# Per-sample selected residual layers, masked score pooling, and a normalised adapter

A Trainium2 kernel in raw Bass, and a series of changes to it. Each change is traced through the code, then its result is given.

The kernel runs eight batches through a four-stage software pipeline: layer 0 with its scores, masked softmax pooling with the layer 2 matmuls, the layer 2 residual with the adapter, and layer norm with the store. Each engine has its own program made of an unrolled prologue, one unrolled step, a two-trip loop of two steps, one more step and a tail. Most SBUF buffers come in pairs chosen by the batch's parity, and eight PSUM banks are shared by name among the stages. TensorE does the matmuls and transposes, VectorE and ScalarE evacuate PSUM, GpSimd chooses masks and adds the residual after the layer norm, and SP issues the loads and stores. Only counted semaphores order one engine behind another, and a reload of a buffer waits for the readers of the batch two earlier.

## The inputs

The reference program's inputs, by name, type and shape:

~~~text
x: float32 [8, 256, 256]
itok_B_0_63: int32 [8]
itok_B_0_2: int32 [8]
itok_B_0_7: int32 [8]
itok_B_0_6: int32 [8]
L0_cond_W: float32 [64, 256, 256]
L0_cond_b: float32 [64, 256]
L1_cond_W1: float32 [256, 64]
L1_cond_b1: float32 [64]
L1_cond_v: float32 [64]
L2_cond_weight: float32 [8, 256, 256]
L2_cond_bias: float32 [8, 256]
L3_cond_down_w: float32 [8, 256, 128]
L3_cond_down_b: float32 [8, 128]
L3_cond_up_w: float32 [8, 128, 256]
L3_cond_up_b: float32 [8, 256]
L3_cond_ln_g: float32 [8, 256]
L3_cond_ln_b: float32 [8, 256]
~~~

## The kernel

This version passes the check below.

~~~python
from contextlib import ExitStack
import concourse.bass as bass
from concourse import mybir
F32 = mybir.dt.float32
I32 = mybir.dt.int32
ALU = mybir.AluOpType
ACT = mybir.ActivationFunctionType
AX = mybir.AxisListType
P = 128
BATCHES, SEQ, DIM = 8, 256, 256
CH = DIM // P
TB = SEQ // P
ATT = 64
BOT = 128
NTYPES = 3
ROW = CH * DIM
W0_COLS = ROW + CH
W2_COLS = ROW + CH
W3_COLS = CH * BOT + DIM + 1 + 3 * CH
MASK_COLS = P + 2 * TB
MASKED = 1e30
HUGE = 3e38
EPS = 1e-5
WARMUP = 3
STAGES = 4
STEPS = BATCHES + STAGES - 1
LOOP_FROM, LOOP_TO = 3, 7
def build(nc, xT, w0, w1, b1, v, w2, w3, ids, out):
    with ExitStack() as ctx:
        def sb(name, shape, dt=F32):
            return ctx.enter_context(nc.sbuf_tensor(name, shape, dt))
        def pair(name, shape, dt=F32):
            return [sb(f"{name}{i}", shape, dt) for i in range(2)]
        def bank(name):
            return ctx.enter_context(nc.psum_tensor(name, [P, 512], F32))
        def sem(name):
            return ctx.enter_context(nc.semaphore(name))
        ident = sb("ident", [P, P])
        ones = sb("ones", [P, P])
        masks = sb("masks", [P, NTYPES, MASK_COLS])
        half_neg = sb("half_neg", [P, TB])
        w1_sb = sb("w1_sb", [P, CH, ATT])
        b1_sb = sb("b1_sb", [P, ATT])
        v_sb = sb("v_sb", [P, ATT])
        ids_sb = sb("ids_sb", [1, 4 * BATCHES], I32)
        x0_fm = pair("x0_fm", [P, CH, SEQ])
        w0_sb = pair("w0_sb", [P, W0_COLS])
        w2_sb = pair("w2_sb", [P, W2_COLS])
        w3_sb = pair("w3_sb", [P, W3_COLS])
        x1_fm = pair("x1_fm", [P, CH, SEQ])
        x1_tm = pair("x1_tm", [P, TB, DIM])
        pre = pair("pre", [P, TB, ATT])
        att = pair("att", [P, TB, ATT])
        attv = pair("attv", [P, TB, ATT])
        nscore = pair("nscore", [P, TB])
        mask_b = pair("mask_b", [P, MASK_COLS])
        rcount = pair("rcount", [P, TB])
        nbmax = pair("nbmax", [P, TB])
        nbmax_o = pair("nbmax_o", [P, TB])
        dkey = pair("dkey", [P, TB])
        nmasked = pair("nmasked", [P, TB, P])
        nmax = pair("nmax", [P, TB])
        dother = pair("dother", [P, TB])
        prob = pair("prob", [P, TB, P])
        psum_row = pair("psum_row", [P, TB])
        wother = pair("wother", [P, TB])
        rowsum = pair("rowsum", [P, TB])
        rsum = pair("rsum", [P, TB])
        rdenom = pair("rdenom", [P, TB])
        wother_n = pair("wother_n", [P, TB])
        prob_n = pair("prob_n", [P, TB, P])
        prob_t = pair("prob_t", [P, TB, P + 4])
        wother_all = pair("wother_all", [P, SEQ])
        x2_fm = pair("x2_fm", [P, CH, SEQ])
        x3_fm = pair("x3_fm", [P, CH, SEQ])
        z_fm = pair("z_fm", [P, SEQ])
        y_fm = pair("y_fm", [P, CH, SEQ])
        stats = pair("stats", [P, TB, 6])
        meanvar = pair("meanvar", [P, TB, 2])
        veps = pair("veps", [P, TB])
        rstd = pair("rstd", [P, TB])
        nmean = pair("nmean", [P, TB])
        n_tm = pair("n_tm", [P, TB, DIM])
        scaled = pair("scaled", [P, CH, SEQ])
        out_fm = pair("out_fm", [P, CH, SEQ])
        gb = pair("gb", [P, 2 * CH])
        x3b = sb("x3b", [P, CH, SEQ])
        ps_l0 = bank("ps_l0")
        ps_x1 = bank("ps_x1")
        ps_xp = bank("ps_xp")
        ps_du = bank("ps_du")
        ps_pl = bank("ps_pl")
        ps_y = bank("ps_y")
        ps_s = bank("ps_s")
        ps_t = bank("ps_t")
        scores = ps_s[:, 0:SEQ]
        key_sums = ps_s[:, SEQ:SEQ + TB]
        down = ps_du[:, SEQ:2 * SEQ]
        ps_up = [ps_du[:, 0:SEQ], ps_x1[:, 0:SEQ]]
        ps_l2 = [ps_pl[:, 0:SEQ], ps_x1[:, 0:SEQ]]
        ps_l2_last = [ps_pl[:, 0:SEQ], ps_l0[:, 0:SEQ]]
        ps_yt = [ps_y[:, s * DIM:(s + 1) * DIM] for s in range(TB)]
        ps_yt_last = [ps_t[:, 0:DIM], ps_l0[:, 0:DIM]]
        ps_n = [ps_y[:, 0:SEQ], ps_y[:, SEQ:2 * SEQ]]
        ps_n_last = [ps_xp[:, 0:SEQ], ps_s[:, 0:SEQ]]
        ps_pool = [x[:, :].rearrange("p (b n) -> p b n", b=TB) for x in (ps_pl, ps_t)]
        ids_in = sem("ids_in")
        consts_in = sem("consts_in")
        x0_in = [sem(f"x0_in{i}") for i in range(2)]
        w0_in = [sem(f"w0_in{i}") for i in range(2)]
        w2_in = [sem(f"w2_in{i}") for i in range(2)]
        w3_in = [sem(f"w3_in{i}") for i in range(2)]
        stored = [sem(f"stored{i}") for i in range(2)]
        gp_own = sem("gp_own")
        ident_ready = sem("ident_ready")
        l0_done = sem("l0_done")
        down_done = sem("down_done")
        probt_done = sem("probt_done")
        up_done = sem("up_done")
        pool_done = sem("pool_done")
        ksum_done = sem("ksum_done")
        x1t_done = sem("x1t_done")
        att_done = sem("att_done")
        nt_done = sem("nt_done")
        yt_done = sem("yt_done")
        l2_done = sem("l2_done")
        score_done = sem("score_done")
        nbmax_ready = sem("nbmax_ready")
        nbmax_o_ready = sem("nbmax_o_ready")
        dkey_ready = sem("dkey_ready")
        nmask_ready = sem("nmask_ready")
        dother_ready = sem("dother_ready")
        rowsum_ready = sem("rowsum_ready")
        probn_ready = sem("probn_ready")
        wothern_ready = sem("wothern_ready")
        x1fm_ready = sem("x1fm_ready")
        rcount_ready = sem("rcount_ready")
        rsum_ready = sem("rsum_ready")
        veps_ready = sem("veps_ready")
        rdenom_ready = sem("rdenom_ready")
        yfm_ready = sem("yfm_ready")
        x2fm_ready = sem("x2fm_ready")
        pre_ready = sem("pre_ready")
        nscore_ready = sem("nscore_ready")
        stats_ready = sem("stats_ready")
        meanvar_ready = sem("meanvar_ready")
        nmean_ready = sem("nmean_ready")
        x3fm_ready = sem("x3fm_ready")
        gb_ready = sem("gb_ready")
        x3b_ready = sem("x3b_ready")
        last_n_ready = sem("last_n_ready")
        last_out_ready = sem("last_out_ready")
        ekey_ready = sem("ekey_ready")
        wother_ready = sem("wother_ready")
        prob_ready = sem("prob_ready")
        z_ready = sem("z_ready")
        probt_ready = sem("probt_ready")
        wall_ready = sem("wall_ready")
        x1tm_ready = sem("x1tm_ready")
        tanh_ready = sem("tanh_ready")
        scaled_ready = sem("scaled_ready")
        ntm_ready = sem("ntm_ready")
        mask_ready = sem("mask_ready")
        rstd_ready = sem("rstd_ready")
        out_ready = sem("out_ready")
        def run(eng, step):
            step(0, LOOP_FROM - 1)
            with eng.Fori(0, (LOOP_TO - LOOP_FROM) // 2) as q:
                step(q, LOOP_FROM)
                step(q, LOOP_FROM + 1)
            step(0, LOOP_TO)
        def batch(q, r):
            if isinstance(q, int) and not 0 <= 2 * q + r < BATCHES:
                return None
            return 2 * q + r, r % 2, q + r // 2
        def upto(b, per_batch=1):
            return b * per_batch + per_batch
        def in_step(q, r):
            return [batch(q, r - s) for s in range(STAGES)] + [batch(q, r + 1)]
        HEAD = [batch(0, b) for b in range(3)]
        TAIL = [batch(0, b) for b in range(BATCHES - 3, BATCHES)]
        block = ctx.enter_context(nc.Block())
        @block.sync
        def _(sp):
            def row(table, b, field, n):
                return sp.value_load(table[0:1, bass.ds(b + field * BATCHES, 1)], min_val=0, max_val=n - 1)
            def load_x_w0(X, early=False):
                b, p, n = X
                if not early:
                    sp.wait_ge(l0_done, upto(b - 2, CH))
                    sp.wait_ge(x1fm_ready, upto(b - 2, CH))
                sp.dma_start(x0_fm[p][:, :, :], xT[bass.ds(b, 1), :, :, :].rearrange("o p c s -> (o p) c s")).then_inc(x0_in[p], 16)
                i = row(ids if early else ids_sb, b, 0, w0.shape[0])
                sp.dma_start(w0_sb[p][:, :], w0[bass.ds(i, 1), :, :].rearrange("o p n -> (o p) n")).then_inc(w0_in[p], 16)
            def load_w2(X, early=False):
                b, p, n = X
                if not early:
                    sp.wait_ge(l2_done, upto(b - 2, CH))
                    sp.wait_ge(x3fm_ready, upto(b - 2, CH))
                i = row(ids if early else ids_sb, b, 2, w2.shape[0])
                sp.dma_start(w2_sb[p][:, :], w2[bass.ds(i, 1), :, :].rearrange("o p n -> (o p) n")).then_inc(w2_in[p], 16)
            def load_w3(X, early=False):
                b, p, n = X
                if not early:
                    sp.wait_ge(yfm_ready, upto(b - 2, CH))
                i = row(ids if early else ids_sb, b, 3, w3.shape[0])
                sp.dma_start(w3_sb[p][:, :], w3[bass.ds(i, 1), :, :].rearrange("o p n -> (o p) n")).then_inc(w3_in[p], 16)
            def store(X):
                b, p, n = X
                sp.wait_ge(out_ready, upto(b, CH))
                sp.dma_start(out[bass.ds(b, 1), :, :, :].rearrange("o p c s -> (o p) c s"), out_fm[p][:, :, :]).then_inc(stored[p], 16)
            b0, b1_, b2 = HEAD
            load_x_w0(b0, early=True)
            sp.dma_start(w1_sb[:, :, :], w1).then_inc(consts_in, 16)
            sp.dma_start(b1_sb[:, :], b1.to_broadcast([P, ATT])).then_inc(consts_in, 16)
            sp.dma_start(v_sb[:, :], v.to_broadcast([P, ATT])).then_inc(consts_in, 16)
            sp.dma_start(ids_sb[:, :], ids).then_inc(ids_in, 16)
            load_x_w0(b1_, early=True)
            load_w2(b0, early=True)
            sp.wait_ge(ids_in, 16)
            load_x_w0(b2)
            load_w2(b1_, early=True)
            load_w3(b0, early=True)
            def step(q, r):
                A, B, C, D, N = in_step(q, r)
                if N:
                    load_x_w0(N)
                load_w2(A)
                load_w3(B, early=isinstance(q, int) and B[0] < 2)
                if D:
                    store(D)
            run(sp, step)
            t5, t6, t7 = TAIL
            load_w3(t7)
            store(t5)
            store(t6)
            b, p, n = t7
            for m in range(CH):
                sp.wait_ge(last_out_ready, m + 1)
                sp.dma_start(out[b, :, m, :], out_fm[p][:, m, :]).then_inc(stored[p], 16)
            sp.wait_ge(stored[1 - p], 16 * (BATCHES // 2))
            sp.wait_ge(stored[p], 16 * (BATCHES // 2 - 1 + CH))
        @block.tensor
        def _(pe):
            def l0_half(X, m):
                b, p, n = X
                if m == 0:
                    pe.wait_ge(x0_in[p], (n + 1) * 16)
                    pe.wait_ge(w0_in[p], (n + 1) * 16)
                else:
                    pe.wait_ge(x1fm_ready, CH * b + 1)
                for k in range(CH):
                    mm = nc.tensor.matmul(ps_l0[:, m * SEQ:(m + 1) * SEQ], w0_sb[p][:, k * DIM + m * P:k * DIM + (m + 1) * P],
                                          x0_fm[p][:, k, :], start=(k == 0), stop=(k == CH - 1))
                mm.then_inc(l0_done, 1)
            def x1_to_tm(X):
                b, p, n = X
                pe.wait_ge(x1fm_ready, upto(b, CH))
                for k in range(CH):
                    for s in range(TB):
                        mm = nc.tensor.transpose(ps_x1[:, s * DIM + k * P:s * DIM + (k + 1) * P],
                                                 x1_fm[p][:, k, s * P:(s + 1) * P], ident[:, :])
                mm.then_inc(x1t_done, 1)
            def score_layer(X):
                b, p, n = X
                for s in range(TB):
                    for k in range(CH):
                        mm = nc.tensor.matmul(ps_t[:, s * ATT:(s + 1) * ATT], x1_fm[p][:, k, s * P:(s + 1) * P],
                                              w1_sb[:, k, :], start=(k == 0), stop=(k == CH - 1))
                mm.then_inc(att_done, 1)
            def score_rows(X):
                b, p, n = X
                pe.wait_ge(nscore_ready, upto(b, TB))
                for l in range(TB):
                    mm = nc.tensor.transpose(scores[:, l * P:(l + 1) * P], nscore[p][:, l:l + 1].to_broadcast([P, P]), ident[:, :])
                mm.then_inc(score_done, 1)
            def key_sum_rows(X):
                b, p, n = X
                pe.wait_ge(ekey_ready, upto(b))
                pe.wait_ge(nmask_ready, upto(b, TB))
                nc.tensor.matmul(key_sums, ones[:, :], prob_t[p][:, :, P], start=True, stop=True).then_inc(ksum_done, 1)
            def transpose_probs(X):
                b, p, n = X
                pe.wait_ge(wothern_ready, upto(b))
                for j in range(TB):
                    nc.tensor.transpose(ps_xp[:, SEQ + j * P:SEQ + (j + 1) * P], wother_n[p][:, j:j + 1].to_broadcast([P, P]), ident[:, :])
                pe.wait_ge(probn_ready, upto(b, TB))
                for j in range(TB):
                    mm = nc.tensor.transpose(ps_xp[:, j * P:(j + 1) * P], prob_n[p][:, j, :], ident[:, :])
                mm.then_inc(probt_done, 1)
            def pool_half(X, m):
                b, p, n = X
                pe.wait_ge(probt_ready, upto(b))
                for j in range(TB):
                    mm = nc.tensor.matmul(ps_pool[m][:, j, 0:P + 1], x1_tm[p][:, j, m * P:(m + 1) * P],
                                          prob_t[p][:, j, 0:P + 1], start=True, stop=True)
                mm.then_inc(pool_done, 1)
            def l2(X, banks):
                b, p, n = X
                pe.wait_ge(w2_in[p], (n + 1) * 16)
                for k in range(CH):
                    pe.wait_ge(x2fm_ready, TB * CH * b + TB * (k + 1))
                    for m in range(CH):
                        mm = nc.tensor.matmul(banks[m], w2_sb[p][:, k * DIM + m * P:k * DIM + (m + 1) * P],
                                              x2_fm[p][:, k, :], start=(k == 0), stop=(k == CH - 1))
                        if k == CH - 1:
                            mm.then_inc(l2_done, 1)
            def adapter_down(X):
                b, p, n = X
                pe.wait_ge(w3_in[p], (n + 1) * 16)
                for k in range(CH):
                    pe.wait_ge(x3fm_ready, CH * b + k + 1)
                    mm = nc.tensor.matmul(down, w3_sb[p][:, k * BOT:(k + 1) * BOT], x3_fm[p][:, k, :],
                                          start=(k == 0), stop=(k == CH - 1))
                mm.then_inc(down_done, 1)
            def adapter_up(X, x1_in_bank=None):
                b, p, n = X
                pe.wait_ge(z_ready, upto(b))
                for m in range(CH):
                    if m == 1 and x1_in_bank:
                        pe.wait_ge(x1tm_ready, upto(x1_in_bank[0]))
                    nc.tensor.matmul(ps_up[m], w3_sb[p][:, CH * BOT + m * P:CH * BOT + (m + 1) * P],
                                     z_fm[p][:, :], start=True, stop=True).then_inc(up_done, 1)
            def y_to_tm(X, blocks):
                b, p, n = X
                pe.wait_ge(yfm_ready, upto(b, CH))
                for s in range(TB):
                    for k in range(CH):
                        mm = nc.tensor.transpose(blocks[s][:, k * P:(k + 1) * P], y_fm[p][:, k, s * P:(s + 1) * P], ident[:, :])
                    mm.then_inc(yt_done, 1)
            def n_to_fm(X, chunks):
                b, p, n = X
                for k in range(CH):
                    for s in range(TB):
                        mm = nc.tensor.transpose(chunks[k][:, s * P:(s + 1) * P], n_tm[p][:, s, k * P:(k + 1) * P], ident[:, :])
                    mm.then_inc(nt_done, 1)
            pe.wait_ge(ident_ready, 1)
            for _ in range(WARMUP):
                nc.tensor.matmul(ps_y[:, :], ident[:, :], ident[:, :].rearrange("p (o n) -> p o n", o=1).to_broadcast([P, 4, P]),
                                 start=True, stop=True)
            b0, b1_, b2 = HEAD
            l0_half(b0, 0)
            l0_half(b0, 1)
            x1_to_tm(b0)
            pe.wait_ge(consts_in, 48)
            score_layer(b0)
            l0_half(b1_, 0)
            score_rows(b0)
            l0_half(b1_, 1)
            x1_to_tm(b1_)
            key_sum_rows(b0)
            score_layer(b1_)
            transpose_probs(b0)
            l0_half(b2, 0)
            pool_half(b0, 0)
            score_rows(b1_)
            pool_half(b0, 1)
            pe.wait_ge(x1tm_ready, upto(1))
            l2(b0, ps_l2)
            def step(q, r):
                A, B, C, D, N = in_step(q, r)
                key_sum_rows(B)
                l0_half(A, 1)
                adapter_down(C)
                x1_to_tm(A)
                score_layer(A)
                adapter_up(C, x1_in_bank=A)
                transpose_probs(B)
                if D:
                    pe.wait_ge(ntm_ready, upto(D[0]))
                    n_to_fm(D, ps_n)
                if N:
                    l0_half(N, 0)
                pool_half(B, 0)
                score_rows(A)
                pool_half(B, 1)
                if D:
                    pe.wait_ge(scaled_ready, upto(D[0], CH))
                y_to_tm(C, ps_yt)
                l2(B, ps_l2)
            run(pe, step)
            t5, t6, t7 = TAIL
            key_sum_rows(t7)
            adapter_down(t6)
            transpose_probs(t7)
            adapter_up(t6)
            pool_half(t7, 0)
            pool_half(t7, 1)
            pe.wait_ge(ntm_ready, upto(t5[0]))
            n_to_fm(t5, ps_n)
            l2(t7, ps_l2_last)
            pe.wait_ge(scaled_ready, upto(t5[0], CH))
            y_to_tm(t6, ps_yt)
            adapter_down(t7)
            adapter_up(t7)
            y_to_tm(t7, ps_yt_last)
            pe.wait_ge(ntm_ready, upto(t6[0]))
            n_to_fm(t6, ps_n_last)
            pe.wait_ge(ntm_ready, upto(t7[0]))
            pe.wait_ge(last_n_ready, 1)
            pe.wait_ge(scaled_ready, upto(t6[0], CH))
            n_to_fm(t7, ps_n_last)
        @block.vector
        def _(dve):
            def x1_half(X, m):
                b, p, n = X
                dve.wait_ge(l0_done, CH * b + m + 1)
                nc.vector.scalar_tensor_tensor(x1_fm[p][:, m, :], ps_l0[:, m * SEQ:(m + 1) * SEQ], w0_sb[p][:, ROW + m:ROW + m + 1],
                                               x0_fm[p][:, m, :], ALU.add, ALU.add).then_inc(x1fm_ready, 1)
            def score_bias(X):
                b, p, n = X
                dve.wait_ge(att_done, upto(b))
                nc.vector.tensor_tensor(pre[p][:, :, :], ps_t[:, 0:TB * ATT].rearrange("p (s a) -> p s a", s=TB),
                                        b1_sb[:, :].rearrange("p (o a) -> p o a", o=1).to_broadcast([P, TB, ATT]), ALU.add).then_inc(pre_ready, 1)
            def score_sums(X):
                b, p, n = X
                dve.wait_ge(consts_in, 48)
                dve.wait_ge(tanh_ready, upto(b))
                for s in range(TB):
                    nc.vector.tensor_tensor_reduce(attv[p][:, s, :], att[p][:, s, :], v_sb[:, :], -1.0, 0.0,
                                                   ALU.mult, ALU.add, nscore[p][:, s:s + 1]).then_inc(nscore_ready, 1)
            def block_maxima(X):
                b, p, n = X
                dve.wait_ge(mask_ready, upto(b))
                dve.wait_ge(score_done, upto(b))
                nc.vector.reciprocal(rcount[p][:, :], mask_b[p][:, P + TB:P + 2 * TB]).then_inc(rcount_ready, 1)
                nc.vector.tensor_reduce(nbmax[p][:, :], scores.rearrange("p (b l) -> p b l", b=TB), AX.X, ALU.min).then_inc(nbmax_ready, 1)
            def other_maxima(X):
                b, p, n = X
                dve.wait_ge(nbmax_ready, upto(b))
                for j in range(TB):
                    nc.vector.tensor_tensor(nbmax_o[p][:, j:j + 1], nbmax[p][:, 1 - j:2 - j], mask_b[p][:, P + j:P + j + 1], ALU.add).then_inc(nbmax_o_ready, 1)
                dve.wait_ge(nbmax_o_ready, upto(b, TB))
                nc.vector.tensor_tensor(dkey[p][:, :], nbmax[p][:, :], nscore[p][:, :], ALU.subtract).then_inc(dkey_ready, 1)
            def row_maxima(X):
                b, p, n = X
                for j in range(TB):
                    nc.vector.tensor_tensor_reduce(nmasked[p][:, j, :], scores[:, j * P:(j + 1) * P], mask_b[p][:, 0:P],
                                                   1.0, nbmax_o[p][:, j:j + 1], ALU.add, ALU.min, nmax[p][:, j:j + 1]).then_inc(nmask_ready, 1)
                dve.wait_ge(nmask_ready, upto(b, TB))
                nc.vector.tensor_tensor(dother[p][:, :], nmax[p][:, :], nbmax_o[p][:, :], ALU.subtract).then_inc(dother_ready, 1)
            def row_sums(X):
                b, p, n = X
                dve.wait_ge(prob_ready, upto(b, TB))
                dve.wait_ge(wother_ready, upto(b))
                dve.wait_ge(ksum_done, upto(b))
                for j in range(TB):
                    nc.vector.scalar_tensor_tensor(rowsum[p][:, j:j + 1], wother[p][:, j:j + 1], key_sums[:, 1 - j:2 - j],
                                                   psum_row[p][:, j:j + 1], ALU.mult, ALU.add).then_inc(rowsum_ready, 1)
            def row_sums_inverse(X):
                b, p, n = X
                dve.wait_ge(rowsum_ready, upto(b, TB))
                nc.vector.reciprocal(rsum[p][:, :], rowsum[p][:, :]).then_inc(rsum_ready, 1)
            def row_denominators(X):
                b, p, n = X
                dve.wait_ge(rsum_ready, upto(b))
                dve.wait_ge(rcount_ready, upto(b))
                nc.vector.tensor_tensor(rdenom[p][:, :], rsum[p][:, :], rcount[p][:, :], ALU.mult).then_inc(rdenom_ready, 1)
            def normalise(X):
                b, p, n = X
                dve.wait_ge(rdenom_ready, upto(b))
                nc.vector.tensor_tensor(wother_n[p][:, :], wother[p][:, :], rdenom[p][:, :], ALU.mult).then_inc(wothern_ready, 1)
                for j in range(TB):
                    nc.vector.scalar_tensor_tensor(prob_n[p][:, j, :], prob[p][:, j, :], rdenom[p][:, j:j + 1], ident[:, :],
                                                   ALU.mult, ALU.add).then_inc(probn_ready, 1)
            def x2_half(X, m):
                b, p, n = X
                if m == 0:
                    dve.wait_ge(wall_ready, upto(b))
                dve.wait_ge(pool_done, CH * b + m + 1)
                for j in range(TB):
                    nc.vector.scalar_tensor_tensor(x2_fm[p][:, m, j * P:(j + 1) * P], wother_all[p][:, j * P:(j + 1) * P],
                                                   ps_pool[m][:, 1 - j, P:P + 1], ps_pool[m][:, j, 0:P],
                                                   ALU.mult, ALU.add).then_inc(x2fm_ready, 1)
            def x3_half(X, m, banks=ps_l2):
                b, p, n = X
                dve.wait_ge(l2_done, CH * b + m + 1)
                nc.vector.scalar_tensor_tensor(x3_fm[p][:, m, :], banks[m], w2_sb[p][:, ROW + m:ROW + m + 1],
                                               x2_fm[p][:, m, :], ALU.add, ALU.add).then_inc(x3fm_ready, 1)
            def y_half(X, m):
                b, p, n = X
                c = CH * BOT + DIM + 1 + m
                dve.wait_ge(up_done, CH * b + m + 1)
                nc.vector.scalar_tensor_tensor(y_fm[p][:, m, :], ps_up[m], w3_sb[p][:, c:c + 1],
                                               x3_fm[p][:, m, :], ALU.add, ALU.add).then_inc(yfm_ready, 1)
                if m == 0:
                    c = CH * BOT + DIM + 1 + CH
                    nc.vector.tensor_copy(gb[p][:, :], w3_sb[p][:, c:c + 2 * CH]).then_inc(gb_ready, 1)
            def y_stats(X, blocks):
                b, p, n = X
                if blocks is ps_yt:
                    dve.wait_ge(yt_done, upto(b, TB))
                for s in range(TB):
                    if blocks is not ps_yt:
                        dve.wait_ge(yt_done, TB * b + s + 1)
                    nc.vector.bn_stats(stats[p][:, s, :], blocks[s]).then_inc(stats_ready, 1)
            def y_mean_var(X):
                b, p, n = X
                for s in range(TB):
                    nc.vector.bn_aggr(meanvar[p][:, s, :], stats[p][:, s, :]).then_inc(meanvar_ready, 1)
            def y_var_eps(X):
                b, p, n = X
                dve.wait_ge(meanvar_ready, upto(b, TB))
                nc.vector.tensor_scalar(veps[p][:, :], meanvar[p][:, :, 1], EPS, None, ALU.add).then_inc(veps_ready, 1)
            def y_shift(X):
                b, p, n = X
                dve.wait_ge(rstd_ready, upto(b))
                nc.vector.scalar_tensor_tensor(nmean[p][:, :], meanvar[p][:, :, 0], -1.0, rstd[p][:, :], ALU.mult, ALU.mult).then_inc(nmean_ready, 1)
            dve.wait_ge(consts_in, 48)
            dve.wait_ge(ident_ready, 1)
            b0, b1_, b2 = HEAD
            x1_half(b0, 0)
            x1_half(b0, 1)
            score_bias(b0)
            score_sums(b0)
            x1_half(b1_, 0)
            block_maxima(b0)
            other_maxima(b0)
            row_maxima(b0)
            x1_half(b1_, 1)
            row_sums(b0)
            row_sums_inverse(b0)
            row_denominators(b0)
            normalise(b0)
            score_bias(b1_)
            score_sums(b1_)
            x1_half(b2, 0)
            x2_half(b0, 0)
            block_maxima(b1_)
            other_maxima(b1_)
            x2_half(b0, 1)
            row_maxima(b1_)
            def step(q, r):
                A, B, C, D, N = in_step(q, r)
                dve.wait_ge(mask_ready, upto(A[0]))
                x3_half(C, 0)
                if D:
                    dve.wait_ge(stats_ready, upto(D[0], TB))
                x3_half(C, 1)
                row_sums(B)
                if D:
                    y_mean_var(D)
                row_sums_inverse(B)
                x1_half(A, 1)
                if D:
                    y_var_eps(D)
                row_denominators(B)
                normalise(B)
                if D:
                    y_shift(D)
                score_bias(A)
                y_half(C, 0)
                score_sums(A)
                y_half(C, 1)
                if N:
                    x1_half(N, 0)
                x2_half(B, 0)
                block_maxima(A)
                other_maxima(A)
                x2_half(B, 1)
                row_maxima(A)
                y_stats(C, ps_yt)
            run(dve, step)
            t5, t6, t7 = TAIL
            row_sums(t7)
            dve.wait_ge(out_ready, upto(t6[0] - 2, CH))
            x3_half(t6, 0)
            row_sums_inverse(t7)
            x3_half(t6, 1)
            row_denominators(t7)
            dve.wait_ge(stats_ready, upto(t5[0], TB))
            y_mean_var(t5)
            normalise(t7)
            y_var_eps(t5)
            y_shift(t5)
            y_half(t6, 0)
            x2_half(t7, 0)
            x2_half(t7, 1)
            y_half(t6, 1)
            dve.wait_ge(out_ready, upto(t7[0] - 2, CH))
            x3_half(t7, 0, ps_l2_last)
            x3_half(t7, 1, ps_l2_last)
            y_stats(t6, ps_yt)
            dve.wait_ge(stats_ready, upto(t6[0], TB))
            y_mean_var(t6)
            y_var_eps(t6)
            y_shift(t6)
            y_half(t7, 0)
            y_half(t7, 1)
            y_stats(t7, ps_yt_last)
            dve.wait_ge(stats_ready, upto(t7[0], TB))
            y_mean_var(t7)
            y_var_eps(t7)
            b, p, n = t7
            dve.wait_ge(gb_ready, upto(b))
            for m in range(CH):
                nc.vector.tensor_scalar(x3b[:, m, :], x3_fm[p][:, m, :], gb[p][:, CH + m:CH + m + 1], None, ALU.add).then_inc(x3b_ready, 1)
            y_shift(t7)
            dve.wait_ge(nmean_ready, upto(b))
            nc.vector.tensor_scalar(n_tm[p][:, 1, :], ps_yt_last[1], rstd[p][:, 1:2], nmean[p][:, 1:2],
                                    ALU.mult, ALU.add).then_inc(last_n_ready, 1)
            dve.wait_ge(x3b_ready, CH)
            dve.wait_ge(stored[p], 16 * n)
            for m in range(CH):
                dve.wait_ge(nt_done, CH * b + m + 1)
                nc.vector.scalar_tensor_tensor(out_fm[p][:, m, :], ps_n_last[m], gb[p][:, m:m + 1], x3b[:, m, :],
                                               ALU.mult, ALU.add).then_inc(last_out_ready, 1)
        @block.scalar
        def _(act):
            def copy_x1(X):
                b, p, n = X
                act.wait_ge(x1t_done, upto(b))
                nc.scalar.copy(x1_tm[p][:, :, :].rearrange("p s d -> p (s d)"), ps_x1[:, :]).then_inc(x1tm_ready, 1)
            def score_tanh(X):
                b, p, n = X
                act.wait_ge(pre_ready, upto(b))
                nc.scalar.activation(att[p][:, :, :], pre[p][:, :, :], ACT.Tanh).then_inc(tanh_ready, 1)
            def softmax_exps(X):
                b, p, n = X
                act.wait_ge(dkey_ready, upto(b))
                nc.scalar.activation(prob_t[p][:, :, P], dkey[p][:, :], ACT.Exp).then_inc(ekey_ready, 1)
                for j in range(TB):
                    act.wait_ge(nmask_ready, TB * b + j + 1)
                    nc.scalar.activation(prob[p][:, j, :], nmasked[p][:, j, :], ACT.Exp, bias=nmax[p][:, j:j + 1], scale=-1.0,
                                         accum_out=psum_row[p][:, j:j + 1]).then_inc(prob_ready, 1)
                act.wait_ge(dother_ready, upto(b))
                nc.scalar.activation(wother[p][:, :], dother[p][:, :], ACT.Exp).then_inc(wother_ready, 1)
            def copy_probs(X):
                b, p, n = X
                act.wait_ge(probt_done, upto(b))
                nc.scalar.copy(prob_t[p][:, :, 0:P], ps_xp[:, 0:SEQ].rearrange("p (b j) -> p b j", b=TB)).then_inc(probt_ready, 1)
                nc.scalar.copy(wother_all[p][:, :], ps_xp[:, SEQ:2 * SEQ]).then_inc(wall_ready, 1)
            def bottleneck_relu(X):
                b, p, n = X
                act.wait_ge(down_done, upto(b))
                c = CH * BOT + DIM
                nc.scalar.activation(z_fm[p][:, :], down, ACT.Relu, bias=w3_sb[p][:, c:c + 1]).then_inc(z_ready, 1)
            def y_normalise(X, blocks):
                b, p, n = X
                act.wait_ge(nmean_ready, upto(b))
                for s, y in enumerate(blocks):
                    a = nc.scalar.activation(n_tm[p][:, s, :], y, ACT.Identity,
                                             scale=rstd[p][:, s:s + 1], bias=nmean[p][:, s:s + 1])
                a.then_inc(ntm_ready, 1)
            def scale_n(X, chunks):
                b, p, n = X
                act.wait_ge(gb_ready, upto(b))
                act.wait_ge(nt_done, upto(b, CH))
                for m in range(CH):
                    nc.scalar.activation(scaled[p][:, m, :], chunks[m], ACT.Identity,
                                         scale=gb[p][:, m:m + 1], bias=gb[p][:, CH + m:CH + m + 1]).then_inc(scaled_ready, 1)
            b0, b1_, b2 = HEAD
            copy_x1(b0)
            score_tanh(b0)
            softmax_exps(b0)
            copy_x1(b1_)
            score_tanh(b1_)
            copy_probs(b0)
            softmax_exps(b1_)
            def step(q, r):
                A, B, C, D, N = in_step(q, r)
                bottleneck_relu(C)
                copy_x1(A)
                if D:
                    y_normalise(D, ps_yt)
                score_tanh(A)
                copy_probs(B)
                if D:
                    scale_n(D, ps_n)
                softmax_exps(A)
            run(act, step)
            t5, t6, t7 = TAIL
            bottleneck_relu(t6)
            copy_probs(t7)
            y_normalise(t5, ps_yt)
            scale_n(t5, ps_n)
            bottleneck_relu(t7)
            y_normalise(t6, ps_yt)
            scale_n(t6, ps_n_last)
            y_normalise(t7, ps_yt_last[:1])
        @block.gpsimd
        def _(pool):
            own = 0
            def made(ins):
                nonlocal own
                own += 1
                ins.then_inc(gp_own, 1)
                pool.wait_ge(gp_own, own)
            made(nc.gpsimd.memset(ones[:, :], 1.0))
            nc.gpsimd.affine_select(out=ident[:, :], in_=ones[:, :], pattern=[[-1, P]], compare_op=ALU.is_equal,
                                    fill=0.0, base=0, channel_multiplier=1).then_inc(ident_ready, 1)
            made(nc.gpsimd.memset(masks[:, :, :], 0.0))
            nc.gpsimd.memset(half_neg[:, :], -0.5)
            part = [masks[:, k, 0:P] for k in range(NTYPES)]
            nc.gpsimd.affine_select(out=part[0], in_=part[0], pattern=[[-1, P]], compare_op=ALU.is_ge,
                                    fill=MASKED, base=0, channel_multiplier=1)
            nc.gpsimd.affine_select(out=part[1], in_=part[1], pattern=[[1, P]], compare_op=ALU.is_ge,
                                    fill=MASKED, base=0, channel_multiplier=-1)
            nc.gpsimd.affine_select(out=part[2], in_=part[2], pattern=[[1, P]], compare_op=ALU.not_equal,
                                    fill=MASKED, base=0, channel_multiplier=-1)
            nc.gpsimd.memset(masks[:, 0, P:P + 1], MASKED)
            nc.gpsimd.memset(masks[:, 1, P + 1:P + 2], MASKED)
            for j in range(TB):
                c = P + TB + j
                nc.gpsimd.iota(masks[:, 0, c:c + 1], pattern=[[1, 1]], base=j * P + 1, channel_multiplier=1,
                               allow_small_or_imprecise_dtypes=True)
                nc.gpsimd.iota(masks[:, 1, c:c + 1], pattern=[[1, 1]], base=SEQ - j * P, channel_multiplier=-1,
                               allow_small_or_imprecise_dtypes=True)
                last = nc.gpsimd.memset(masks[:, 2, c:c + 1], float(SEQ - 1))
            made(last)
            pool.wait_ge(ids_in, 16)
            def choose_mask(X, early=False):
                b, p, n = X
                if not early:
                    pool.wait_ge(nmask_ready, upto(b - 2, TB))
                kind = pool.value_load(ids_sb[0:1, bass.ds(b + BATCHES, 1)], min_val=0, max_val=NTYPES - 1)
                nc.gpsimd.tensor_copy(mask_b[p][:, :], masks[:, bass.ds(kind, 1), :].rearrange("p o n -> p (o n)")).then_inc(mask_ready, 1)
            def y_rstd(X):
                b, p, n = X
                pool.wait_ge(veps_ready, upto(b))
                nc.gpsimd.tensor_tensor(rstd[p][:, :], veps[p][:, :], half_neg[:, :], ALU.pow).then_inc(rstd_ready, 1)
            def output(X):
                b, p, n = X
                if not isinstance(b, int) or b >= 2:
                    pool.wait_ge(stored[p], n * 16)
                for m in range(CH):
                    pool.wait_ge(scaled_ready, CH * b + m + 1)
                    nc.gpsimd.tensor_tensor(out_fm[p][:, m, :], scaled[p][:, m, :], x3_fm[p][:, m, :], ALU.add).then_inc(out_ready, 1)
            b0, b1_, b2 = HEAD
            choose_mask(b0, early=True)
            choose_mask(b1_, early=True)
            choose_mask(b2)
            def step(q, r):
                A, B, C, D, N = in_step(q, r)
                if D:
                    y_rstd(D)
                    output(D)
                if N:
                    choose_mask(N)
            run(pool, step)
            t5, t6, t7 = TAIL
            y_rstd(t5)
            output(t5)
            y_rstd(t6)
            y_rstd(t7)
            output(t6)
def kernel(x, itok_B_0_63, itok_B_0_2, itok_B_0_7, itok_B_0_6, L0_cond_W, L0_cond_b, L1_cond_W1, L1_cond_b1, L1_cond_v,
           L2_cond_weight, L2_cond_bias, L3_cond_down_w, L3_cond_down_b, L3_cond_up_w, L3_cond_up_b, L3_cond_ln_g, L3_cond_ln_b):
    import numpy as np
    import concourse.bacc as bacc
    from concourse.bass_utils import run_bass_kernel_spmd
    def rows(w):
        n, d, m = w.shape
        return w.reshape(n, d // P, P, m).transpose(0, 2, 1, 3).reshape(n, P, -1)
    a = {k: np.asarray(v) for k, v in dict(
        x=x, W0=L0_cond_W, b0=L0_cond_b, W1=L1_cond_W1, b1=L1_cond_b1, v=L1_cond_v, W2=L2_cond_weight, b2=L2_cond_bias,
        Wd=L3_cond_down_w, bd=L3_cond_down_b, Wu=L3_cond_up_w, bu=L3_cond_up_b, g=L3_cond_ln_g, b=L3_cond_ln_b).items()}
    host = {
        "xT": rows(a["x"].transpose(0, 2, 1)).reshape(BATCHES, P, CH, SEQ),
        "w0": np.concatenate([rows(a["W0"]), rows(a["b0"][:, :, None])], axis=2),
        "w1": rows(a["W1"][None]).reshape(P, CH, ATT),
        "b1": a["b1"].reshape(1, ATT),
        "v": a["v"].reshape(1, ATT),
        "w2": np.concatenate([rows(a["W2"].transpose(0, 2, 1)), rows(a["b2"][:, :, None])], axis=2),
        "w3": np.concatenate([rows(a["Wd"]), a["Wu"], a["bd"][:, :, None]]
                             + [rows(a[k][:, :, None]) for k in ("bu", "g", "b")], axis=2),
        "ids": np.concatenate([np.asarray(i) for i in (itok_B_0_63, itok_B_0_2, itok_B_0_7, itok_B_0_6)]).reshape(1, 4 * BATCHES),
    }
    nc = bacc.Bacc("TRN2", target_bir_lowering=False, num_devices=1)
    arrays, args = {}, []
    for name, arr in host.items():
        arr = np.ascontiguousarray(arr)
        arrays[f"{name}_dram"] = arr
        args.append(nc.dram_tensor(f"{name}_dram", arr.shape, mybir.dt.from_np(arr.dtype), kind="ExternalInput").ap())
    args.append(nc.dram_tensor("out_dram", (BATCHES, P, CH, SEQ), F32, kind="ExternalOutput").ap())
    build(nc, *args)
    r = run_bass_kernel_spmd(nc, [arrays], core_ids=[0])
    got = r.results[0]["out_dram"]
    return got.transpose(0, 3, 2, 1).reshape(BATCHES, SEQ, DIM)
~~~

## The check

Each version is built for the chip and then run in the instruction-level simulator with its race detector on. The run must end, and the outputs must be finite and agree with the reference within bounds. A version can fail by a data race (a PSUM bank conflict among them), a semaphore race, a deadlock, NaN or inf, wrong values, a read of memory that it has not written, or a refusal by the build. The simulator fills memory that was never written with NaN and refuses most reads of bytes that still belong to an earlier tile.

## Change 1, to the kernel above

~~~diff
--- before.py
+++ after.py
@@ -99,8 +99,6 @@
         ps_up = [ps_du[:, 0:SEQ], ps_x1[:, 0:SEQ]]
         ps_l2 = [ps_pl[:, 0:SEQ], ps_x1[:, 0:SEQ]]
         ps_l2_last = [ps_pl[:, 0:SEQ], ps_l0[:, 0:SEQ]]
-        ps_yt = [ps_y[:, s * DIM:(s + 1) * DIM] for s in range(TB)]
-        ps_yt_last = [ps_t[:, 0:DIM], ps_l0[:, 0:DIM]]
         ps_n = [ps_y[:, 0:SEQ], ps_y[:, SEQ:2 * SEQ]]
         ps_n_last = [ps_xp[:, 0:SEQ], ps_s[:, 0:SEQ]]
         ps_pool = [x[:, :].rearrange("p (b n) -> p b n", b=TB) for x in (ps_pl, ps_t)]
@@ -321,13 +319,14 @@
                         pe.wait_ge(x1tm_ready, upto(x1_in_bank[0]))
                     nc.tensor.matmul(ps_up[m], w3_sb[p][:, CH * BOT + m * P:CH * BOT + (m + 1) * P],
                                      z_fm[p][:, :], start=True, stop=True).then_inc(up_done, 1)
-            def y_to_tm(X, blocks):
+            def y_to_tm(X, bank):
                 b, p, n = X
                 pe.wait_ge(yfm_ready, upto(b, CH))
                 for s in range(TB):
                     for k in range(CH):
-                        mm = nc.tensor.transpose(blocks[s][:, k * P:(k + 1) * P], y_fm[p][:, k, s * P:(s + 1) * P], ident[:, :])
-                    mm.then_inc(yt_done, 1)
+                        mm = nc.tensor.transpose(bank[:, s * DIM + k * P:s * DIM + (k + 1) * P],
+                                                 y_fm[p][:, k, s * P:(s + 1) * P], ident[:, :])
+                mm.then_inc(yt_done, 1)
             def n_to_fm(X, chunks):
                 b, p, n = X
                 for k in range(CH):
@@ -376,7 +375,7 @@
                 pool_half(B, 1)
                 if D:
                     pe.wait_ge(scaled_ready, upto(D[0], CH))
-                y_to_tm(C, ps_yt)
+                y_to_tm(C, ps_y)
                 l2(B, ps_l2)
             run(pe, step)
             t5, t6, t7 = TAIL
@@ -390,10 +389,10 @@
             n_to_fm(t5, ps_n)
             l2(t7, ps_l2_last)
             pe.wait_ge(scaled_ready, upto(t5[0], CH))
-            y_to_tm(t6, ps_yt)
+            y_to_tm(t6, ps_y)
             adapter_down(t7)
             adapter_up(t7)
-            y_to_tm(t7, ps_yt_last)
+            y_to_tm(t7, ps_t)
             pe.wait_ge(ntm_ready, upto(t6[0]))
             n_to_fm(t6, ps_n_last)
             pe.wait_ge(ntm_ready, upto(t7[0]))
@@ -486,14 +485,11 @@
                 if m == 0:
                     c = CH * BOT + DIM + 1 + CH
                     nc.vector.tensor_copy(gb[p][:, :], w3_sb[p][:, c:c + 2 * CH]).then_inc(gb_ready, 1)
-            def y_stats(X, blocks):
-                b, p, n = X
-                if blocks is ps_yt:
-                    dve.wait_ge(yt_done, upto(b, TB))
+            def y_stats(X, bank):
+                b, p, n = X
+                dve.wait_ge(yt_done, upto(b))
                 for s in range(TB):
-                    if blocks is not ps_yt:
-                        dve.wait_ge(yt_done, TB * b + s + 1)
-                    nc.vector.bn_stats(stats[p][:, s, :], blocks[s]).then_inc(stats_ready, 1)
+                    nc.vector.bn_stats(stats[p][:, s, :], bank[:, s * DIM:(s + 1) * DIM]).then_inc(stats_ready, 1)
             def y_mean_var(X):
                 b, p, n = X
                 for s in range(TB):
@@ -559,7 +555,7 @@
                 other_maxima(A)
                 x2_half(B, 1)
                 row_maxima(A)
-                y_stats(C, ps_yt)
+                y_stats(C, ps_y)
             run(dve, step)
             t5, t6, t7 = TAIL
             row_sums(t7)
@@ -580,14 +576,14 @@
             dve.wait_ge(out_ready, upto(t7[0] - 2, CH))
             x3_half(t7, 0, ps_l2_last)
             x3_half(t7, 1, ps_l2_last)
-            y_stats(t6, ps_yt)
+            y_stats(t6, ps_y)
             dve.wait_ge(stats_ready, upto(t6[0], TB))
             y_mean_var(t6)
             y_var_eps(t6)
             y_shift(t6)
             y_half(t7, 0)
             y_half(t7, 1)
-            y_stats(t7, ps_yt_last)
+            y_stats(t7, ps_t)
             dve.wait_ge(stats_ready, upto(t7[0], TB))
             y_mean_var(t7)
             y_var_eps(t7)
@@ -597,7 +593,7 @@
                 nc.vector.tensor_scalar(x3b[:, m, :], x3_fm[p][:, m, :], gb[p][:, CH + m:CH + m + 1], None, ALU.add).then_inc(x3b_ready, 1)
             y_shift(t7)
             dve.wait_ge(nmean_ready, upto(b))
-            nc.vector.tensor_scalar(n_tm[p][:, 1, :], ps_yt_last[1], rstd[p][:, 1:2], nmean[p][:, 1:2],
+            nc.vector.tensor_scalar(n_tm[p][:, 1, :], ps_t[:, DIM:2 * DIM], rstd[p][:, 1:2], nmean[p][:, 1:2],
                                     ALU.mult, ALU.add).then_inc(last_n_ready, 1)
             dve.wait_ge(x3b_ready, CH)
             dve.wait_ge(stored[p], 16 * n)
@@ -635,18 +631,18 @@
                 act.wait_ge(down_done, upto(b))
                 c = CH * BOT + DIM
                 nc.scalar.activation(z_fm[p][:, :], down, ACT.Relu, bias=w3_sb[p][:, c:c + 1]).then_inc(z_ready, 1)
-            def y_normalise(X, blocks):
+            def y_normalise(X, bank, blocks=TB):
                 b, p, n = X
                 act.wait_ge(nmean_ready, upto(b))
-                for s, y in enumerate(blocks):
-                    a = nc.scalar.activation(n_tm[p][:, s, :], y, ACT.Identity,
+                for s in range(blocks):
+                    a = nc.scalar.activation(n_tm[p][:, s, :], bank[:, s * DIM:(s + 1) * DIM], ACT.Identity,
                                              scale=rstd[p][:, s:s + 1], bias=nmean[p][:, s:s + 1])
                 a.then_inc(ntm_ready, 1)
             def scale_n(X, chunks):
                 b, p, n = X
                 act.wait_ge(gb_ready, upto(b))
-                act.wait_ge(nt_done, upto(b, CH))
                 for m in range(CH):
+                    act.wait_ge(nt_done, CH * b + m + 1)
                     nc.scalar.activation(scaled[p][:, m, :], chunks[m], ACT.Identity,
                                          scale=gb[p][:, m:m + 1], bias=gb[p][:, CH + m:CH + m + 1]).then_inc(scaled_ready, 1)
             b0, b1_, b2 = HEAD
@@ -662,7 +658,7 @@
                 bottleneck_relu(C)
                 copy_x1(A)
                 if D:
-                    y_normalise(D, ps_yt)
+                    y_normalise(D, ps_y)
                 score_tanh(A)
                 copy_probs(B)
                 if D:
@@ -672,12 +668,12 @@
             t5, t6, t7 = TAIL
             bottleneck_relu(t6)
             copy_probs(t7)
-            y_normalise(t5, ps_yt)
+            y_normalise(t5, ps_y)
             scale_n(t5, ps_n)
             bottleneck_relu(t7)
-            y_normalise(t6, ps_yt)
+            y_normalise(t6, ps_y)
             scale_n(t6, ps_n_last)
-            y_normalise(t7, ps_yt_last[:1])
+            y_normalise(t7, ps_t, blocks=1)
         @block.gpsimd
         def _(pool):
             own = 0
~~~

The change makes `y_to_tm`, `y_stats` and `y_normalise` take a whole bank, raises `yt_done` once per batch, puts both last blocks in `ps_t`, and lets `scale_n` wait per chunk. Two things are to be checked: whether `scale_n` reads a chunk of `ps_y` only when `n_to_fm` is not writing that bank, and whether the last batch's ScalarE and VectorE reads of `ps_t` never overlap.

`ps_n` is `[ps_y[:, 0:SEQ], ps_y[:, SEQ:2 * SEQ]]`, so both chunks lie in one bank of 512 fp32 columns, 2048 bytes. In `n_to_fm`, PE makes two transposes into chunk 0 and raises `nt_done` to 2b+1, then two into chunk 1 and raises it to 2b+2. `scale_n` now waits for `CH * b + m + 1`, which is 2b+1 for m = 0. ScalarE may therefore read `ps_y[:, 0:SEQ]` while PE still writes columns 256:512 on the same 128 partitions. The PSUM page of the Trainium skill forbids two engines in one bank and quadrant at once, even at disjoint columns. Nothing else orders this read behind the second pair.

In the tail, both `y_normalise(t7, ps_t, blocks=1)` and VectorE's `tensor_scalar` on `ps_t[:, DIM:2 * DIM]` wait for `nmean_ready` to reach 8. No line orders one read of `ps_t` behind the other, so this is a second fault. The first is met earlier, at batch 0 in the first loop step.

Verdict: it fails with a data race.

Result: the version failed with a data race.

~~~text
PsumBankConflict: PSUM bank conflict (core 0): Activation READ(ps_y) and the earlier PE WRITE(ps_y) both use PSUM bank 5, partitions 0-31, and nothing orders them: the earlier instruction is PE instruction #104 and engine Activation is only synchronized with PE instructions through #102. Two engines may not access one 2048-byte PSUM bank within the same 32-partition quadrant at the same time, reads included and whether or not their bytes overlap (here partitions 0-127 on PE and 0-127 on Activation): the bank is one single-ported RAM per partition and the hardware does not arbitrate. On trn2 the NEFF runs to completion and NRT reports TRAINIUM_NC_ERROR_TYPE_PSUM_COLLISION (NRT_EXEC_COMPLETED_WITH_ERR, code 1004), a colliding read can return corrupted data and a colliding Activation or DVE write is mostly dropped; measured for every pairing of a PE write, an Activation read or write and a DVE read or write in one block, clean across quadrants and across banks. Order the two with a semaphore wait, or put them on different banks. (neuron-cc's scheduler fences such pairs, in a pass concourse does not run; Tile serializes the accesses to each PSUM bank.)
[cut]
~~~

## Change 2, to the kernel above

~~~diff
--- before.py
+++ after.py
@@ -559,7 +559,7 @@
                 other_maxima(A)
                 x2_half(B, 1)
                 row_maxima(A)
-                y_stats(C, ps_yt)
+                y_stats(C, ps_y)
             run(dve, step)
             t5, t6, t7 = TAIL
             row_sums(t7)
@@ -580,7 +580,7 @@
             dve.wait_ge(out_ready, upto(t7[0] - 2, CH))
             x3_half(t7, 0, ps_l2_last)
             x3_half(t7, 1, ps_l2_last)
-            y_stats(t6, ps_yt)
+            y_stats(t6, ps_y)
             dve.wait_ge(stats_ready, upto(t6[0], TB))
             y_mean_var(t6)
             y_var_eps(t6)
~~~

The change passes the bank `ps_y` instead of the list `ps_yt` to `y_stats` in the loop step and for `t6`, leaving the body of `y_stats` as it was. Two things are to be checked: whether `blocks[s]` on `ps_y` names the `[P, DIM]` block that `y_to_tm` wrote, and whether the `yt_done` waits selected by `blocks is ps_yt` keep `bn_stats` clear of PE writes to that bank.

`ps_y` is a PSUM tensor of shape `[P, 512]`, while `ps_yt` is a Python list of two `[P, DIM]` views of it. `y_stats` still evaluates `blocks[s]`. On the list this picks columns 0:256 or 256:512 of all 128 partitions. On the tensor an integer index picks row s and drops the partition dimension, which leaves 512 columns as the leading dimension. `bn_stats` writes `stats[p][:, s, :]`, which spans 128 partitions. The SBUF page of the Trainium skill takes an operand's partitions from dim 0, so the input claims 512 against the output's 128. The build stops at the first traced call, `y_stats(C, ps_y)` in `step(0, LOOP_FROM - 1)`.

The test `blocks is ps_yt` is now false, so the wait becomes `TB * b + s + 1`. At 2b+1 PE has finished only block 0 and may still transpose block 1 into the same bank. That would be a collision of `bn_stats` with PE, a second fault. It is never reached, because the refusal comes before any simulation.

Verdict: the build refuses it.

Result: the version was refused by the build.

~~~text
AssertionError: bn_stats partition size mismatch: AP[0] has 128 partitions, AP[1] has 512 partitions
  line 563, in _: run(dve, step)
  line 167, in run: step(0, LOOP_FROM - 1)
  line 562, in step: y_stats(C, ps_y)
  line 496, in y_stats: nc.vector.bn_stats(stats[p][:, s, :], blocks[s]).then_inc(stats_ready, 1)
~~~

## Change 3, to the kernel above

~~~diff
--- before.py
+++ after.py
@@ -2,6 +2,7 @@
 import concourse.bass as bass
 from concourse import mybir
 F32 = mybir.dt.float32
+F32R = mybir.dt.float32r
 I32 = mybir.dt.int32
 ALU = mybir.AluOpType
 ACT = mybir.ActivationFunctionType
@@ -45,6 +46,10 @@
         ids_sb = sb("ids_sb", [1, 4 * BATCHES], I32)
         x0_fm = pair("x0_fm", [P, CH, SEQ])
         w0_sb = pair("w0_sb", [P, W0_COLS])
+        x0_hi = pair("x0_hi", [P, ROW], F32R)
+        x0_lo = pair("x0_lo", [P, ROW], F32R)
+        w0_hi = pair("w0_hi", [P, ROW], F32R)
+        w0_lo = pair("w0_lo", [P, ROW], F32R)
         w2_sb = pair("w2_sb", [P, W2_COLS])
         w3_sb = pair("w3_sb", [P, W3_COLS])
         x1_fm = pair("x1_fm", [P, CH, SEQ])
@@ -159,9 +164,13 @@
         x1tm_ready = sem("x1tm_ready")
         tanh_ready = sem("tanh_ready")
         scaled_ready = sem("scaled_ready")
+        x0hi_ready = sem("x0hi_ready")
+        w0hi_ready = sem("w0hi_ready")
         ntm_ready = sem("ntm_ready")
         mask_ready = sem("mask_ready")
         rstd_ready = sem("rstd_ready")
+        x0lo_ready = sem("x0lo_ready")
+        w0lo_ready = sem("w0lo_ready")
         out_ready = sem("out_ready")
         def run(eng, step):
             step(0, LOOP_FROM - 1)
@@ -253,6 +262,23 @@
                     mm = nc.tensor.matmul(ps_l0[:, m * SEQ:(m + 1) * SEQ], w0_sb[p][:, k * DIM + m * P:k * DIM + (m + 1) * P],
                                           x0_fm[p][:, k, :], start=(k == 0), stop=(k == CH - 1))
                 mm.then_inc(l0_done, 1)
+            def l0_half_in_parts(X, m):
+                b, p, n = X
+                if m == 1:
+                    pe.wait_ge(x1fm_ready, CH * b + 1)
+                products = [(w0_hi, x0_hi), (w0_hi, x0_lo), (w0_lo, x0_hi)]
+                for i, (w, x) in enumerate(products):
+                    if m == 0:
+                        if i == 0:
+                            pe.wait_ge(x0hi_ready, b)
+                            pe.wait_ge(w0hi_ready, b)
+                        else:
+                            pe.wait_ge((x0lo_ready, w0lo_ready)[i - 1], b)
+                    for k in range(CH):
+                        mm = nc.tensor.matmul(ps_l0[:, m * SEQ:(m + 1) * SEQ], w[p][:, k * DIM + m * P:k * DIM + (m + 1) * P],
+                                              x[p][:, k * SEQ:(k + 1) * SEQ], start=(i == 0 and k == 0),
+                                              stop=(i == len(products) - 1 and k == CH - 1))
+                mm.then_inc(l0_done, 1)
             def x1_to_tm(X):
                 b, p, n = X
                 pe.wait_ge(x1fm_ready, upto(b, CH))
@@ -344,14 +370,14 @@
             x1_to_tm(b0)
             pe.wait_ge(consts_in, 48)
             score_layer(b0)
-            l0_half(b1_, 0)
+            l0_half_in_parts(b1_, 0)
             score_rows(b0)
-            l0_half(b1_, 1)
+            l0_half_in_parts(b1_, 1)
             x1_to_tm(b1_)
             key_sum_rows(b0)
             score_layer(b1_)
             transpose_probs(b0)
-            l0_half(b2, 0)
+            l0_half_in_parts(b2, 0)
             pool_half(b0, 0)
             score_rows(b1_)
             pool_half(b0, 1)
@@ -360,7 +386,7 @@
             def step(q, r):
                 A, B, C, D, N = in_step(q, r)
                 key_sum_rows(B)
-                l0_half(A, 1)
+                l0_half_in_parts(A, 1)
                 adapter_down(C)
                 x1_to_tm(A)
                 score_layer(A)
@@ -370,7 +396,7 @@
                     pe.wait_ge(ntm_ready, upto(D[0]))
                     n_to_fm(D, ps_n)
                 if N:
-                    l0_half(N, 0)
+                    l0_half_in_parts(N, 0)
                 pool_half(B, 0)
                 score_rows(A)
                 pool_half(B, 1)
@@ -607,6 +633,12 @@
                                                ALU.mult, ALU.add).then_inc(last_out_ready, 1)
         @block.scalar
         def _(act):
+            def high_parts(X):
+                b, p, n = X
+                act.wait_ge(x0_in[p], (n + 1) * 16)
+                nc.scalar.copy(x0_hi[p][:, :], x0_fm[p][:, :, :].rearrange("p c s -> p (c s)")).then_inc(x0hi_ready, 1)
+                act.wait_ge(w0_in[p], (n + 1) * 16)
+                nc.scalar.copy(w0_hi[p][:, :], w0_sb[p][:, 0:ROW]).then_inc(w0hi_ready, 1)
             def copy_x1(X):
                 b, p, n = X
                 act.wait_ge(x1t_done, upto(b))
@@ -650,15 +682,19 @@
                     nc.scalar.activation(scaled[p][:, m, :], chunks[m], ACT.Identity,
                                          scale=gb[p][:, m:m + 1], bias=gb[p][:, CH + m:CH + m + 1]).then_inc(scaled_ready, 1)
             b0, b1_, b2 = HEAD
+            high_parts(b1_)
             copy_x1(b0)
             score_tanh(b0)
             softmax_exps(b0)
+            high_parts(b2)
             copy_x1(b1_)
             score_tanh(b1_)
             copy_probs(b0)
             softmax_exps(b1_)
             def step(q, r):
                 A, B, C, D, N = in_step(q, r)
+                if N:
+                    high_parts(N)
                 bottleneck_relu(C)
                 copy_x1(A)
                 if D:
@@ -715,6 +751,14 @@
                     pool.wait_ge(nmask_ready, upto(b - 2, TB))
                 kind = pool.value_load(ids_sb[0:1, bass.ds(b + BATCHES, 1)], min_val=0, max_val=NTYPES - 1)
                 nc.gpsimd.tensor_copy(mask_b[p][:, :], masks[:, bass.ds(kind, 1), :].rearrange("p o n -> p (o n)")).then_inc(mask_ready, 1)
+            def low_part(X, whole, high, low, high_ready, ready):
+                b, p, n = X
+                pool.wait_ge(high_ready, b)
+                nc.gpsimd.tensor_tensor(low[p][:, :], whole, high[p][:, :], ALU.subtract).then_inc(ready, 1)
+            def low_x0(X):
+                low_part(X, x0_fm[X[1]][:, :, :].rearrange("p c s -> p (c s)"), x0_hi, x0_lo, x0hi_ready, x0lo_ready)
+            def low_w0(X):
+                low_part(X, w0_sb[X[1]][:, 0:ROW], w0_hi, w0_lo, w0hi_ready, w0lo_ready)
             def y_rstd(X):
                 b, p, n = X
                 pool.wait_ge(veps_ready, upto(b))
@@ -728,12 +772,21 @@
                     nc.gpsimd.tensor_tensor(out_fm[p][:, m, :], scaled[p][:, m, :], x3_fm[p][:, m, :], ALU.add).then_inc(out_ready, 1)
             b0, b1_, b2 = HEAD
             choose_mask(b0, early=True)
+            low_x0(b1_)
+            low_w0(b1_)
             choose_mask(b1_, early=True)
+            low_x0(b2)
+            low_w0(b2)
             choose_mask(b2)
             def step(q, r):
                 A, B, C, D, N = in_step(q, r)
+                if N:
+                    low_x0(N)
                 if D:
                     y_rstd(D)
+                if N:
+                    low_w0(N)
+                if D:
                     output(D)
                 if N:
                     choose_mask(N)
~~~

The change computes layer 0 of every batch after the first as three products of F32R high and low parts, made by ScalarE and GpSimd. Two things are to be checked: whether the waits in `l0_half_in_parts` cover every part both halves read, with counts that skip batch 0, and whether no part buffer, `x0_fm` or `w0_sb` is overwritten before its last reader two batches earlier finishes.

Parts exist from batch 1 on, so each of the four part semaphores stands at b once batch b's part is made. `l0_half_in_parts(X, 0)` waits for b on `x0hi_ready` and `w0hi_ready`, then on `x0lo_ready`, then on `w0lo_ready`, each before the product that reads it. The call with m = 1 comes later in PE's program, so those waits have passed. Its own wait, `x1fm_ready` at 2b+1, frees the bank of `x1_half`'s read.

Batch b+2 is the next writer of each buffer of a parity. `load_x_w0` for it waits for `l0_done` and `x1fm_ready` at 2b+2. From batch 1 on, PE reached that `l0_done` after waiting for ScalarE's copies and GpSimd's subtractions, and `x1fm_ready` covers `x1_half`, so every reader of `x0_fm` and `w0_sb` is done. `high_parts` then waits for this load and `low_part` for `high_parts`, so the parts are rewritten after both halves have read them. `high_parts(N)` waits for the load of N, which waits for layer 0 of batch N-2 and follows SP's earlier loads and stores; these need nothing from the current step, so no wait is circular.

Verdict: it passes the check.

Result: the version passed the check.

## Change 4, on top of change 3

~~~diff
--- before.py
+++ after.py
@@ -370,14 +370,14 @@
             x1_to_tm(b0)
             pe.wait_ge(consts_in, 48)
             score_layer(b0)
-            l0_half_in_parts(b1_, 0)
+            l0_half(b1_, 0)
             score_rows(b0)
-            l0_half_in_parts(b1_, 1)
+            l0_half(b1_, 1)
             x1_to_tm(b1_)
             key_sum_rows(b0)
             score_layer(b1_)
             transpose_probs(b0)
-            l0_half_in_parts(b2, 0)
+            l0_half(b2, 0)
             pool_half(b0, 0)
             score_rows(b1_)
             pool_half(b0, 1)
~~~

The change returns the three layer-0 calls in the PE prologue, both halves of `b1_` and the first of `b2`, to `l0_half`. Two things are to be checked: whether `l0_half_in_parts(A, 1)` for `b2` is ordered after the writes of that batch's four part buffers, and whether the reload of `x0_fm` and `w0_sb` after `b1_` is ordered behind `high_parts` and `low_part` reading them.

`l0_half_in_parts(A, 1)` for batch 2 waits only for `x1fm_ready` at 5; its part waits stand under `if m == 0`, and batch 2's first half is now `l0_half`. The high parts are ordered through ScalarE: `high_parts(b2)` precedes `score_tanh(b1_)` in its strict FIFO, and VectorE waits for that tanh before `x1_half(b2, 0)`. No wait on PE or VectorE along this path covers `low_x0(b2)` or `low_w0(b2)`. That is one fault.

`x0_fm[1]` is reloaded for batch 3 by `load_x_w0(N)` in the first step, after `l0_done` and `x1fm_ready` reach 4. Both halves of `b1_` now wait for the loads and `x1fm_ready`, never for `x0lo_ready`. VectorE's wait on `mask_ready` at 1 covers only `choose_mask(b0)`, which comes before `low_x0(b1_)` on GpSimd. The DMA may thus overwrite `x0_fm[1]` while `low_part` reads it. `w0_sb[1]` and `low_w0(b1_)` are exposed likewise. This race is met first, since SP needs `x1fm_ready` at 4 and PE's half needs 5.

Verdict: it fails with a data race.

Result: the version failed with a data race.

~~~text
RaceCondition: Single-core race (core 0)
WRITE(x0_fm1) without proper synchronization with prior op READ(x0_fm1) which is Pool instruction #22, but this WRITE is only synchronized with Pool instructions through #21. The current op is SDMA packets on HWDGE queue of SP (qSPDynamicHW) engines 0,1,2,3,4,5,6,7,8,9,10,11,12,13,14,15 (#13 on engine 0).
Prior Instruction I-1628 :  PL TensorTensor wait:S[x0hi_ready]>=1 out=[dt.float32r@x0_lo1_set:[[512, 128], [1, 512]]] in=[dt.float32@x0_fm1_set:[[512, 128], [1, 512]], dt.float32r@x0_hi1_set:[[512, 128], [1, 512]]] op=AluOpType.subtract  update:S[x0lo_ready]++1
[cut]
~~~

## Change 5, on top of change 3

~~~diff
--- before.py
+++ after.py
@@ -386,7 +386,7 @@
             def step(q, r):
                 A, B, C, D, N = in_step(q, r)
                 key_sum_rows(B)
-                l0_half_in_parts(A, 1)
+                l0_half(A, 1)
                 adapter_down(C)
                 x1_to_tm(A)
                 score_layer(A)
~~~

The change computes the second layer-0 half in each PE step with `l0_half` on `w0_sb` and `x0_fm`, while first halves stay in `l0_half_in_parts`. Two things are to be checked: whether the loads of `x0_fm` and `w0_sb` are ordered before `l0_half(A, 1)`, whose own wait is on `x1fm_ready`, and whether those buffers and the part buffers are overwritten only after all their readers finish.

`l0_half(A, 1)` takes the branch with `pe.wait_ge(x1fm_ready, CH * b + 1)` and reads `w0_sb[p]` and `x0_fm[p]`. Earlier in PE's program, `l0_half_in_parts` for the same batch with m = 0 waited for `x0hi_ready` and `w0hi_ready` at b. ScalarE raises these in `high_parts`, after waiting for `x0_in[p]` and `w0_in[p]` at (n+1)*16, the full count of that batch's loads. Both buffers are therefore filled before the second half starts, and the `x1fm_ready` wait clears `ps_l0` of VectorE's read.

Batch b+2 reloads them after `l0_done` and `x1fm_ready` reach 2b+2. The second `l0_done` of batch b sits on the last matmul of `l0_half(A, 1)`, so PE has finished reading. The first half waited for all four part semaphores, so `high_parts` and `low_part` have read the buffers too, and `x1fm_ready` covers `x1_half`. `high_parts` of b+2 waits for that reload and `low_part` waits for `high_parts`, so the part buffers are rewritten only after the first half has read them.

Verdict: it passes the check.

Result: the version passed the check.
